# A change to a kernel

A Trainium2 kernel in raw Bass. Each change is traced through the code before it is run; then its result is given, and at the end why.

## The inputs

From the reference program:

~~~python
kernel_name = 'mk_flamingo_gated_d1_seqx_r4_92b591'
~~~

The reference program's inputs, by name, type and shape:

~~~text
x: float32 [8, 100, 1024]
ctx_4096: float32 [8, 361, 1024]
g_xattn: float32 [1]
g_ffn: float32 [1]
L0_ffn_W_gate: float32 [1024, 8]
L0_ffn_b_gate: float32 [8]
L0_ffn_W_e: float32 [8, 1024, 1024]
L0_ffn_b_e: float32 [8, 1024]
~~~

## The kernel

This version passes the check below. Parts that the changes do not touch are left out, as marked.

~~~python
from contextlib import ExitStack
import concourse.bass as bass
from concourse import mybir
F32 = mybir.dt.float32
F32R = mybir.dt.float32r
F16 = mybir.dt.float16
I32 = mybir.dt.int32
ALU = mybir.AluOpType
ACT = mybir.ActivationFunctionType
AX = mybir.AxisListType
P = 128
EPS = 1e-5
TOP_K = 2
# ... lines 14 to 18 left out
def gated_block(nc, x, ctx_rows, ctx_cols, g_xattn, g_ffn, w_gate, b_gate, w_e, b_e, out):
    B, Q, D = x.shape
    KV = ctx_rows.shape[1]
    E = w_gate.shape[2]
# ... lines 23 to 28 stand in the diff
    LAST = len(KV_T) - 1
    HALF_TOK = HALF_B * Q
# ... lines 31 to 34 left out
    assert out.shape[0] == N_TOK + 2 * P and H == D and E == KD == B and N_TOK < FAR
    ORDER = [(0, 0), (1, 0), (0, 1), (1, 1)] + [(e, h) for e in range(2, E) for h in range(HALVES)]
    PLACE = {t: n for n, t in enumerate(ORDER)}
# ... lines 38 to 40 left out
    with es:
        def sem(name):
            return es.enter_context(nc.semaphore(name))
        def sb(name, shape, dt=F32):
            return es.enter_context(nc.sbuf_tensor(name, shape, dt))
        hn_rows = nc.dram_tensor("hn_rows", [N_TOK, D], F32, kind="Internal").ap()
        def region(plan):
            stack = ExitStack()
            made = [stack.enter_context(nc.sbuf_tensor(name, shape, dt)) for name, shape, dt in plan]
            return stack, made
        ident = sb("ident", [P, P])
        before = sb("before", [Q, Q], F16)
        ones = sb("ones", [Q, Q], F16)
# ... lines 54 to 60 stand in the diff
        spare_row = [sb(f"spare_row{h}", [P, 1]) for h in range(HALVES)]
        spare_shift = [sb(f"spare_shift{h}", [P, 1]) for h in range(HALVES)]
        seed_bits = sb("seed_bits", [Q, 2], I32)
        lower_e = sb("lower_e", [Q, E, E])
        zero = sb("zero", [P, 256])
        wg = sb("wg", [P, KD, E])
        bg = sb("bg", [P, E])
# ... lines 68 to 74 left out
        dst_token = sb("dst_token", [P, COLS], I32)
        idx_over = sb("idx_over", [P, 2], I32)
# ... lines 77 to 83 stand in the diff
        guess = [sb(f"guess{j}", [Q, 2]) for j in range(NEWTON)]
        guess_sq = sb("guess_sq", [Q, 2])
        inv_std = sb("inv_std", [Q, 2])
        shift = sb("shift", [Q, 2])
        neg_max = sb("neg_max", [Q, 1])
# ... lines 89 to 98 stand in the diff
        skip = sb("skip", [Q, E])
        slot_skip = sb("slot_skip", [Q, E])
        slot_of = sb("slot_of", [Q, E])
        picked = sb("picked", [Q, TOP_K, E])
        slot_i = sb("slot_i", [Q, TOP_K], I32)
        slot_col_i = sb("slot_col_i", [Q, TOP_K], I32)
        slot_row_i = sb("slot_row_i", [Q, TOP_K], I32)
        slot_col = sb("slot_col", [Q, TOP_K])
        slot_row = sb("slot_row", [Q, TOP_K])
        at_row = sb("at_row", [Q, TOP_K, P], F16)
        tok_col = sb("tok_col", [Q, TOP_K, COLS], F16)
# ... lines 110 to 118 left out
        wl = [sb("wl0", [P, KD, H], F32R), None]
        xg = [sb(f"xg{t}", [P, D]) for t in range(2)]
# ... lines 121 to 133 stand in the diff
        stack.close()
        stack, (raw1,) = region([("raw1", [P, KD, H], F32)])
# ... lines 136 to 139 left out
        bias = [sb(f"bias{t}", [P, H]) for t in range(2)]
        over_rows = sb("over_rows", [P, D])
        xh_over = sb("xh_over", [P, KD, P], F32R)
        xl_over = sb("xl_over", [P, KD, P], F32R)
        raw = [raw0, raw1]
        kT = [kT0, kT1]
# ... lines 146 to 159 stand in the diff
        def y_ps(n):
# ... lines 161 to 166 stand in the diff
        s_x0 = [sem(f"x0_loaded{h}") for h in range(2)]
        s_x = [sem(f"x_loaded{b}") for b in range(1, B)]
        s_kT = [[sem(f"kT_loaded{p}{h}") for h in range(2)] for p in range(2)]
        s_ctx = [[sem(f"ctx_loaded{p}{h}") for h in range(2)] for p in range(2)]
        s_raw = [[sem(f"raw_loaded{p}_{k}") for k in range(KD)] for p in range(2)]
# ... lines 172 to 174 left out
        s_qn = sem("qn_ready")
        s_hn = sem("hn_ready")
# ... lines 177 to 182 stand in the diff
        s_pT = sem("probs_turned")
# ... lines 184 to 193 stand in the diff
        s_sum = sem("chosen_summed")
        s_count = sem("counts_ready")
# ... lines 196 to 243 left out
        def _(sp):
            def load_x(b):
                sp.dma_start(x_all[:, b, :], x[b, :, :]).then_inc(s_x[b - 1], 16)
            def load_keys(b):
                for h in range(2):
                    ks = slice(h * KD // 2, (h + 1) * KD // 2)
                    sp.dma_start(kT[b % 2][:, ks, :], ctx_cols[b, :, ks, :]).then_inc(s_kT[b % 2][h], 16)
            def load_weights(e, k):
                sp.dma_start(raw[e % 2][:, k, :], w_e[e, k * P:(k + 1) * P, :]).then_inc(s_raw[e % 2][k], 16)
            def load_bias(e):
# ... lines 254 to 259 stand in the diff
            load_x(2)
            load_x(3)
            sp.wait_ge(s_scores, 1)
            load_keys(2)
            load_x(4)
            for b in range(2, B):
                if b + 1 < B:
                    sp.wait_ge(s_scores, b)
# ... lines 268 to 272 left out
            sp.wait_ge(s_pT, B)
            for k in range(KD):
                load_weights(1, k)
            sp.wait_ge(s_hn, B)
            sp.wait_ge(s_hstore, 16 * B)
            load_bias(0)
            load_bias(1)
            for e in range(2, E):
                for k in range(KD):
                    sp.wait_ge(s_wfree, KD * (e - 2) + k + 1)
                    load_weights(e, k)
                sp.wait_ge(s_yev, PLACE[e - 2, 1] + 1)
                load_bias(e)
        @block.tensor
# ... lines 287 to 301 stand in the diff
                    mm = nc.tensor.matmul(score_ps, qT[:, k, :], kT[b % 2][:, k, :], start=(k == 0), stop=(k == KD - 1))
# ... lines 303 to 346 stand in the diff
                    mm = nc.tensor.matmul(rank_ps, ones[:, :], chosen_sum[b // HALF_B][:, :], start=False, stop=True)
                mm.then_inc(s_rank, 1)
            def counts(half):
                pe.wait_ge(s_sum, HALF_B * (half + 1))
                nc.tensor.matmul(count_ps, ones[:, :], chosen_sum[half][:, :], start=True, stop=True
                                 ).then_inc(s_count, 1)
            def slots(b):
                pe.wait_ge(s_tok_col, b + 1)
                if b == HALF_B:
                    pe.wait_ge(s_tokens, 1)
                for c in range(TOP_K):
                    mm = nc.tensor.matmul(slot_ps, at_row[:, c, :], tok_col[:, c, :], start=(b % HALF_B == 0 and c == 0),
                                          stop=(b % HALF_B == HALF_B - 1 and c == TOP_K - 1))
                mm.then_inc(s_slots, 1)
            def turn_rows(into, rows):
                for k in range(KD):
                    mm = nc.tensor.transpose(into[:, k * P:(k + 1) * P], rows[:, k * P:(k + 1) * P], ident[:, :])
                return mm
            def turn_tile(n):
                pe.wait_ge(s_gath[n % 2], 16 * (n // 2 + 1))
                if n == 1:
                    pe.wait_ge(s_h, B)
                if n >= 3:
                    pe.wait_ge(s_xl, n)
                turn_rows(xT_ps(n), xg[n % 2]).then_inc(s_xT, 1)
            HH, HL, LH = 0, 1, 2
            def multiply(high, low, p, k, into, products, first, last):
                for c in products:
                    rows, weights = ((high, wh[p]), (high, wl[p]), (low, wh[p]))[c]
                    for n in range(2):
                        mm = nc.tensor.matmul(into[:, n * HB:(n + 1) * HB], rows[:, k, :],
                                              weights[:, k, n * HB:(n + 1) * HB],
                                              start=(k == 0 and c == first), stop=(k == KD - 1 and c == last))
                return mm
            def tile(n, k, products=(HH, HL, LH), last=LH):
                return multiply(xh[n % 2], xl[n % 2], ORDER[n][0] % 2, k, y_ps(n), products, HH, last)
            def turn_over(over_before, j):
                pe.wait_ge(o_gath, 16 * (over_before + j) + 16)
                turn_rows(ps[1], over_rows).then_inc(o_xT, 1)
            def multiply_over(e, over_before, j):
# ... lines 387 to 389 left out
                for k in range(KD):
                    mm = multiply(xh_over, xl_over, e % 2, k, over_ps, (HH, HL, LH), HH, LH)
                mm.then_inc(o_mm, 1)
# ... lines 393 to 396 left out
            def overflow(e, over, over_before):
                with pe.If(over > 0):
                    multiply_over(e, over_before, 0)
                    with pe.If(over > 1):
                        with pe.Fori(1, OVER) as j:
                            with pe.If(over > j):
                                turn_over(over_before, j)
                                multiply_over(e, over_before, j)
# ... lines 405 to 457 stand in the diff
                if k == 3:
                    turn_tile(2)
# ... lines 460 to 463 left out
            mm.then_inc(s_mm, 1)
            for n in range(2, N_TILES):
# ... lines 466 to 475 left out
                for k in range(KD):
                    if half == 0:
                        pe.wait_ge(s_wl, KD * e + k + 1)
                    mm = tile(n, k)
                    if half == 1:
                        mm.then_inc(s_wfree, 1)
# ... lines 482 to 486 left out
                if half == 0:
                    mm.then_inc(s_mm, 1)
        @block.scalar
        def _(act):
            def normalise(dst, b, column_no, done):
                nc.scalar.activation(dst[:, :], x_all[:, b, :], ACT.Identity, bias=shift[:, column_no:column_no + 1],
                                     scale=inv_std[:, column_no:column_no + 1]).then_inc(done, 1)
            def normalise_query(b):
                act.wait_ge(s_xn, b + 1)
                if b > 0:
                    act.wait_ge(s_qT, 2 * b)
                normalise(qn, b, 1, s_qn)
# ... lines 499 to 525 stand in the diff
                nc.scalar.activation(wh[e % 2][:, k, :], raw[e % 2][:, k, :], ACT.Copy).then_inc(s_wh, 1)
            def split_rows(high, turned):
                return nc.scalar.activation(high[:, :, :].rearrange("p k m -> p (k m)"), turned[:, :], ACT.Copy)
            def split_tile(n):
                act.wait_ge(s_xT, n + 1)
                if n >= 2:
                    wait_multiplied(act, n - 2)
                split_rows(xh[n % 2], xT_ps(n)).then_inc(s_xh, 1)
# ... lines 534 to 539 left out
            def split_over(over_before, j):
                act.wait_ge(o_xT, over_before + j + 1)
                split_rows(xh_over, ps[1]).then_inc(o_xh, 1)
            def load_values(b):
                first, rows = KV_T[LAST]
# ... lines 545 to 572 stand in the diff
                    load_values(s + 1)
            normalise_hidden(B - 2)
# ... lines 575 to 588 stand in the diff
            over, over_before = overs(act, 0)
            with act.If(over > 0):
                split_over(over_before, 0)
            for n in range(2, N_TILES):
# ... lines 593 to 601 left out
                for k in early:
                    split_weights(w, k)
                if n + 1 < N_TILES:
                    split_tile(n + 1)
# ... lines 606 to 609 left out
                for k in late:
                    split_weights(w, k)
        @block.vector
        def _(dve):
            steps = [0]
            def link(ins):
                steps[0] += 1
                ins.then_inc(s_dve, 1)
                dve.wait_ge(s_dve, steps[0])
            def measure(b, column_no, h):
                nc_rows = x_all[:, b, h * 512:(h + 1) * 512]
                return nc.vector.bn_stats(stats[:, column_no, h, :], nc_rows)
            def measure_query(b):
                if b > 0:
                    dve.wait_ge(s_x[b - 1], 16)
                for h in range(2):
                    if b == 0:
                        dve.wait_ge(s_x0[h], 16)
                    last = measure(b, 1, h)
                return last
            def norm(call, last, first_col, end_col):
# ... lines 631 to 639 stand in the diff
                link(nc.vector.tensor_tensor(guess[0][:, cols].bitcast(I32), half_bits[:, cols], seed_bits[:, cols],
                                             ALU.add))
                for j in range(NEWTON):
                    r0 = guess[j][:, cols]
                    r1 = guess[j + 1][:, cols] if j + 1 < NEWTON else inv_std[:, cols]
                    link(nc.vector.tensor_tensor(guess_sq[:, cols], r0, r0, ALU.mult))
                    link(nc.vector.tensor_tensor(guess_sq[:, cols], guess_sq[:, cols], neg_half[:, cols], ALU.mult))
                    if j == NEWTON - 1 and call > 0:
                        dve.wait_ge(s_qn, min(call, B))
                        if call > 3:
# ... lines 650 to 662 stand in the diff
                    dve.wait_ge(s_tanh, 1)
                link(nc.vector.reciprocal(inv_sum[:, :], prob_sum[:, :]))
                nc.vector.tensor_tensor(coef[:, :], inv_sum[:, :], tgx[0:Q, :], ALU.mult).then_inc(s_coef, 1)
# ... lines 666 to 671 stand in the diff
                dve.wait_ge(s_h, b + 1)
            def measure_hidden(b):
# ... lines 674 to 692 stand in the diff
                if half == 1:
                    nc.vector.scalar_tensor_tensor(out=slot_skip[:, :], in0=rank_ps, scalar=float(P), in1=skip[:, :],
                                                   op0=ALU.is_ge, op1=ALU.mult)
                nc.vector.tensor_tensor(slot_of[:, :], rank_ps, expert_base[half][:, :], ALU.add
                                        ).then_inc(s_rank_read, 1)
                dve.wait_ge(s_rank_read, b + 1)
                if half == 1:
                    link(nc.vector.tensor_tensor(slot_of[:, :], slot_of[:, :], slot_skip[:, :], ALU.add))
                link(nc.vector.tensor_tensor(picked[:, :, :], slot_of[:, :].unsqueeze(1).to_broadcast([Q, TOP_K, E]),
                                             onehot[:, :, :], ALU.mult))
                with nc.allow_low_precision(reason="whole numbers below 2**13"):
                    link(nc.vector.tensor_reduce(slot_i[:, :], picked[:, :, :], AX.X, ALU.add))
                nc.vector.tensor_scalar(slot_col_i[:, :], slot_i[:, :], 7, None, ALU.logical_shift_right)
                link(nc.vector.tensor_scalar(slot_row_i[:, :], slot_i[:, :], P - 1, None, ALU.bitwise_and))
                nc.vector.tensor_copy(slot_col[:, :], slot_col_i[:, :])
                link(nc.vector.tensor_copy(slot_row[:, :], slot_row_i[:, :]))
                if b > 0:
                    dve.wait_ge(s_slots, b)
                for c in range(TOP_K):
                    nc.vector.tensor_scalar(at_row[:, c, :], iota_slot[:, :], slot_row[:, c:c + 1], None, ALU.is_equal)
                    last = nc.vector.tensor_scalar(tok_col[:, c, :], iota_col[:, :], slot_col[:, c:c + 1],
                                                   tok_far[:, b:b + 1], ALU.is_equal, ALU.mult)
                last.then_inc(s_tok_col, 1)
                if b % HALF_B == 0:
                    nc.vector.tensor_copy(chosen_sum[half][:, :], chosen[:, :]).then_inc(s_sum, 1)
                else:
                    dve.wait_ge(s_sum, b)
                    nc.vector.tensor_tensor(chosen_sum[half][:, :], chosen_sum[half][:, :], chosen[:, :], ALU.add
                                            ).then_inc(s_sum, 1)
            def name_tokens(half):
                dve.wait_ge(s_slots, HALF_B * (half + 1))
# ... lines 724 to 736 left out
                nc.vector.scalar_tensor_tensor(out=some(dst_token), in0=some(acc), scalar=spare_row[half][:, 0:1],
                                               in1=some(is_used), op0=ALU.add, op1=ALU.add).then_inc(s_tokens, 1)
# ... lines 739 to 741 left out
            def fill_table():
# ... lines 743 to 751 left out
                link(nc.vector.tensor_reduce(over_b[:, :], over_m[:, :, :], AX.X, ALU.add))
                nc.vector.tensor_copy(tile_table[:, 1, :], over_b[:, :]).then_inc(s_table, 1)
            def split_weights(e, k):
                dve.wait_ge(s_wh, KD * e + k + 1)
                nc.vector.tensor_tensor(wl[e % 2][:, k, :], raw[e % 2][:, k, :], wh[e % 2][:, k, :], ALU.subtract
                                        ).then_inc(s_wl, 1)
            def split_rows(low, high, turned):
                return nc.vector.tensor_tensor(low[:, :, :].rearrange("p k m -> p (k m)"), turned[:, :],
                                               high[:, :, :].rearrange("p k m -> p (k m)"), ALU.subtract)
            def split_tile(n):
                dve.wait_ge(s_xh, n + 1)
                split_rows(xl[n % 2], xh[n % 2], xT_ps(n)).then_inc(s_xl, 1)
            def finish(banks, e, dst, evacuated, n, ready):
                nc.vector.tensor_tensor(dst[:, :], banks[:, :], bias[e % 2][:, :], ALU.add).then_inc(evacuated, 1)
                dve.wait_ge(evacuated, n)
                nc.vector.tensor_scalar(dst[:, :], dst[:, :], 0.0, tgf_half[:, 0:1], ALU.max, ALU.mult
# ... lines 768 to 778 left out
            def split_over(over_before, j):
                dve.wait_ge(o_xh, over_before + j + 1)
                split_rows(xl_over, xh_over, ps[1]).then_inc(o_xl, 1)
            def evacuate_over(e, over_before, j):
                n = over_before + j
                dve.wait_ge(o_mm, n + 1)
# ... lines 785 to 803 stand in the diff
                    last = measure_query(s + 2)
                if s >= 1:
# ... lines 806 to 829 stand in the diff
            dve.wait_ge(s_hn, B)
            dve.wait_ge(s_tgf, 1)
# ... lines 832 to 837 left out
            for n in range(2, N_TILES):
# ... lines 839 to 852 left out
                for k in early:
                    split_weights(w, k)
                if n + 1 < N_TILES:
                    split_tile(n + 1)
# ... lines 857 to 860 left out
                for k in late:
                    split_weights(w, k)
            evacuate(N_TILES - 1)
        @block.gpsimd
        def _(pool):
            made = [0]
            g = nc.gpsimd
            def link(ins):
                made[0] += 1
                ins.then_inc(s_const0, 1)
            def count_up(t, pattern, base, channel):
                link(g.iota(t, pattern, base=base, channel_multiplier=channel, allow_small_or_imprecise_dtypes=True))
            link(g.memset(ident[:, :], 0.0))
            link(g.memset(before[:, :], 1.0))
            link(g.memset(lower_e[:, :, :], 1.0))
            link(g.iota(seed_bits[:, :], [[0, 2]], base=SEED_BITS, channel_multiplier=0))
            pool.wait_ge(s_const0, made[0])
            link(g.affine_select(out=ident[:, :], in_=ident[:, :], compare_op=ALU.not_equal, fill=1.0, base=0,
                                 pattern=[[-1, P]], channel_multiplier=1))
            link(g.affine_select(out=before[:, :], in_=before[:, :], compare_op=ALU.is_gt, fill=0.0, base=0,
                                 pattern=[[1, Q]], channel_multiplier=-1))
            link(g.affine_select(out=lower_e[:, :, :], in_=lower_e[:, :, :], compare_op=ALU.is_gt, fill=0.0, base=0,
# ... lines 883 to 889 stand in the diff
                count_up(expert_base[h][:, :], [[TILES_E * P, E]], h * (TILES_E - 1) * P, 0)
                count_up(spare_row[h][:, :], [[0, 1]], N_TOK + h * P, 1)
                count_up(spare_shift[h][:, :], [[0, 1]], FAR - N_TOK - h * P, -1)
            count_up(own_row[:, :], [[0, 1]], 0, 1)
            count_up(own_shift[:, :], [[0, 1]], FAR, -1)
            count_up(tok_far[:, :], [[Q, B]], -FAR, 1)
            pool.wait_ge(s_const0, made[0])
# ... lines 897 to 903 stand in the diff
            def store_normed(b):
                pool.wait_ge(s_hn, b + 1)
                g.dma_start(hn_rows[b * Q:(b + 1) * Q, :], hn[:, :]).then_inc(s_hnstore, 16)
            def gather(dst, idx, done, rows=hn_rows):
                g.indirect_dma_start(dst[:, :], None, rows, bass.IndirectOffsetOnAxis(idx, 0)).then_inc(done, 16)
# ... lines 909 to 914 left out
            def add_rows(rows, idx, added):
                g.indirect_dma_start(out, bass.IndirectOffsetOnAxis(idx, 0), rows[:, :], None,
                                     compute_op=ALU.add).then_inc(added, 16)
# ... lines 918 to 956 left out
            for s in range(1, B + 2):
                if s >= 2:
                    store_normed(s - 2)
                if s == 3:
# ... lines 961 to 967 stand in the diff
                    gather_tile(1)
# ... lines 969 to 993 left out
_INS = ["x", "ctx_4096", "g_xattn", "g_ffn", "L0_ffn_W_gate", "L0_ffn_b_gate", "L0_ffn_W_e", "L0_ffn_b_e"]
def kernel(**inputs):
    import numpy as np
# ... lines 997 to 1000 left out
    def give(name, a):
        a = np.ascontiguousarray(a)
        arrays[f"in_{name}"] = a
        args.append(nc.dram_tensor(f"in_{name}", a.shape, mybir.dt.from_np(a.dtype), kind="ExternalInput").ap())
    for name in _INS:
        a = np.asarray(inputs[name])
        if name == "L0_ffn_W_gate":
            a = a.reshape(-1, P, a.shape[1]).transpose(1, 0, 2)
# ... lines 1009 to 1015 stand in the diff
    r = run_bass_kernel_spmd(nc, [arrays], core_ids=[0])
    return r.results[0]["out_rows"][:b * q].reshape(b, q, d)
~~~

## The check

Each version is built for the chip and then run in the instruction-level simulator with its race detector on. The run must end, and the outputs must be finite and agree with the reference within bounds. A version can fail by a data race, a semaphore race, a deadlock, NaN or inf, wrong values, a read of memory that it has not written, or a refusal by the build. The simulator fills memory that was never written with NaN and refuses most reads of bytes that still belong to an earlier tile.

## Change 1, to the kernel above

~~~diff
--- before.py
+++ after.py
@@ -23,6 +23,8 @@
     H = w_e.shape[2]
     KD = D // P
     HB = H // 2
+    QE = Q + E
+    KVE = KV + E
     N_TOK = B * Q
     HALF_B = B // HALVES
     KV_T = [(a, min(P, KV - a)) for a in range(0, KV, P)]
@@ -54,7 +56,9 @@
         iota_slot = sb("iota_slot", [Q, P], F16)
         iota_col = sb("iota_col", [Q, COLS], F16)
         expert_base = [sb(f"expert_base{h}", [Q, E]) for h in range(HALVES)]
-        choice_no = sb("choice_no", [Q, TOP_K, E])
+        expert_no = sb("expert_no", [Q, TOP_K, E])
+        ones_f = sb("ones_f", [P, Q])
+        gate_sum = sb("gate_sum", [Q, E])
         tok_far = sb("tok_far", [Q, B])
         own_row = sb("own_row", [P, 1])
         own_shift = sb("own_shift", [P, 1])
@@ -77,7 +81,8 @@
         slot_acc = sb("slot_acc", [P, COLS])
         is_used = sb("is_used", [P, COLS])
         stats = sb("stats", [Q, 2, 2, 6])
-        mean_var = sb("mean_var", [Q, 2, 2])
+        mean_var = [sb(f"mean_var{r}", [Q, 2, 2]) for r in range(4)]
+        std = [sb(f"std{r}", [Q, 1]) for r in range(2)]
         var_eps = sb("var_eps", [Q, 2])
         neg_half = sb("neg_half", [Q, 2])
         half_bits = sb("half_bits", [Q, 2], I32)
@@ -89,10 +94,13 @@
         prob_sum = sb("prob_sum", [Q, 1])
         inv_sum = sb("inv_sum", [Q, 1])
         coef = sb("coef", [Q, 1])
+        from_query = [sb(f"from_query{r}", [Q, E]) for r in range(2)]
+        from_both = sb("from_both", [Q, E])
+        centred = sb("centred", [Q, E])
+        mean_gap = sb("mean_gap", [Q, 1])
         logit = sb("logit", [Q, E])
-        above = sb("above", [Q, E, E])
-        tied = sb("tied", [Q, E, E])
-        place = sb("place", [Q, E])
+        top = sb("top", [Q, E])
+        top_no = sb("top_no", [Q, E], mybir.dt.uint32)
         onehot = sb("onehot", [Q, TOP_K, E])
         chosen = sb("chosen", [Q, E], F16)
         chosen_sum = [sb(f"chosen_sum{h}", [Q, E], F16) for h in range(HALVES)]
@@ -121,13 +129,12 @@
         xh = [sb(f"xh{t}", [P, KD, P], F32R) for t in range(2)]
         xl = [sb(f"xl{t}", [P, KD, P], F32R) for t in range(2)]
         hn = sb("hn", [Q, D])
-        hnT = sb("hnT", [P, KD, Q])
         stack, (kT0, kT1, qT, probs, _) = region([
-            ("kT0", [P, KD, KV], F32), ("kT1", [P, KD, KV], F32), ("qT", [P, KD, Q], F32),
-            ("probs", [Q, KV], F32), ("gap0", [P, (32768 - 2 * KD * KV * 4 - KD * Q * 4 - KV * 4 - 32) // 4], F32)])
+            ("kT0", [P, KD, KVE], F32), ("kT1", [P, KD, KVE], F32), ("qT", [P, KD, QE], F32),
+            ("probs", [QE, KV], F32), ("gap0", [P, (32768 - 2 * KD * KVE * 4 - KD * QE * 4 - KV * 4 - 32) // 4], F32)])
         stack2, (ctx0, ctx1, probsT, qn, _) = region([
-            ("ctx0", [P, len(KV_T), D], F32), ("ctx1", [P, len(KV_T), D], F32), ("probsT", [P, len(KV_T), Q], F32),
-            ("qn", [Q, D], F32), ("gap1", [P, (32768 - 2 * len(KV_T) * D * 4 - len(KV_T) * Q * 4 - D * 4 - 32) // 4], F32)])
+            ("ctx0", [P, len(KV_T), D], F32), ("ctx1", [P, len(KV_T), D], F32), ("probsT", [P, len(KV_T), QE], F32),
+            ("qn", [Q, D], F32), ("gap1", [P, (32768 - 2 * len(KV_T) * D * 4 - len(KV_T) * QE * 4 - D * 4 - 32) // 4], F32)])
         stack3, (x_all,) = region([("x_all", [Q, B, D], F32)])
         stack3.close()
         stack2.close()
@@ -146,14 +153,13 @@
         ctx_t = [ctx0, ctx1]
         ps = [es.enter_context(nc.psum_tensor(f"ps{j}", [P, 2 * 512], F32)) for j in range(4)]
         att_ps = ps[0][0:Q, 0:D]
-        hT_ps = [ps[1][:, 0:512], ps[1][:, 512:1024]]
-        logit_ps = ps[1][0:Q, 512 + 400:512 + 400 + E]
+        gate_ps = ps[1][0:Q, 512:512 + E]
         qT_ps = [ps[2][:, 0:512], ps[1][:, 0:512]]
-        score_ps = ps[2][0:Q, 512:512 + KV]
+        score_ps = ps[2][0:QE, 512:512 + KVE]
         slot_ps = ps[3][:, 0:COLS]
-        probsT_ps = ps[3][:, 512:512 + len(KV_T) * Q]
-        rank_ps = ps[3][0:Q, 512 + 304:512 + 304 + E]
-        count_ps = ps[3][0:Q, 512 + 320:512 + 320 + E]
+        probsT_ps = ps[3][:, 512:512 + len(KV_T) * QE]
+        rank_ps = ps[3][0:Q, 512 + 328:512 + 328 + E]
+        count_ps = ps[3][0:Q, 512 + 344:512 + 344 + E]
         over_ps = ps[0]
         def xT_ps(n):
             return ps[(2, 0)[n]] if n < 2 else ps[1]
@@ -161,6 +167,10 @@
             return ps[(2, 0)[n]] if n < 2 else ps[3 if n % 2 == 0 else 2]
         s_const0 = sem("const_filled")
         s_const = sem("const_ready")
+        s_gate = sem("gate_loaded")
+        s_gate_sum = sem("gate_summed")
+        s_gate_read = sem("gate_sum_read")
+        s_gate_q = sem("gate_among_queries")
         s_params = sem("params_loaded")
         s_tanh = sem("tanh_ready")
         s_tgf = sem("tgf_half_ready")
@@ -177,6 +187,7 @@
         s_qT = sem("q_turned")
         s_qTe = sem("qT_ready")
         s_scores = sem("scores_ready")
+        s_keys = sem("key_parts_ready")
         s_negmax = sem("neg_max_ready")
         s_probs = sem("probs_ready")
         s_coef = sem("coef_ready")
@@ -184,10 +195,6 @@
         s_pTe = sem("probsT_ready")
         s_att = sem("attention_ready")
         s_h = sem("h_ready")
-        s_hT = sem("hn_turned")
-        s_hTe = sem("hnT_ready")
-        s_logit_ps = sem("logits_multiplied")
-        s_logit = sem("logits_read")
         s_chosen = sem("chosen_ready")
         s_rank = sem("ranks_ready")
         s_rank_read = sem("ranks_read")
@@ -254,6 +261,7 @@
                 sp.dma_start(bias[e % 2][:, :], b_e[e, :].partition_broadcast(P)).then_inc(s_bias[e % 2], 16)
             for h in range(2):
                 sp.dma_start(x_all[:, 0, h * 512:(h + 1) * 512], x[0, :, h * 512:(h + 1) * 512]).then_inc(s_x0[h], 16)
+            sp.dma_start(wg[:, :, :], w_gate).then_inc(s_gate, 16)
             load_keys(0)
             load_x(1)
             load_keys(1)
@@ -287,15 +295,20 @@
         def _(pe):
             def turn_queries(b):
                 pe.wait_ge(s_qn, b + 1)
-                if b >= 3:
-                    pe.wait_ge(s_hTe, 2 * (b - 2))
                 for g in range(2):
                     for j in range(4):
                         mm = nc.tensor.transpose(qT_ps[g][:, j * Q:(j + 1) * Q],
                                                  qn[:, (4 * g + j) * P:(4 * g + j + 1) * P], ident[0:Q, 0:Q])
                     mm.then_inc(s_qT, 1)
+            def sum_gate():
+                pe.wait_ge(s_gate, 16)
+                for k in range(KD):
+                    mm = nc.tensor.matmul(gate_ps, ones_f[:, :], wg[:, k, :], start=(k == 0), stop=(k == KD - 1))
+                mm.then_inc(s_gate_sum, 1)
             def scores(b):
                 pe.wait_ge(s_qTe, 2 * b + 2)
+                if b == 0:
+                    pe.wait_ge(s_gate_q, 1)
                 for k in range(KD):
                     if k % (KD // 2) == 0:
                         pe.wait_ge(s_kT[b % 2][k // (KD // 2)], 16 * (b // 2 + 1))
@@ -303,44 +316,33 @@
                 mm.then_inc(s_scores, 1)
             def turn_probs(b):
                 pe.wait_ge(s_probs, b + 1)
-                if b >= 3:
-                    pe.wait_ge(s_rank_read, b - 2)
+                if b >= 2:
+                    pe.wait_ge(s_rank_read, b - 1)
                 for a, (first, rows) in enumerate(KV_T):
-                    mm = nc.tensor.transpose(probsT_ps[0:rows, a * Q:(a + 1) * Q], probs[:, first:first + rows],
-                                             ident[0:Q, 0:Q])
+                    mm = nc.tensor.transpose(probsT_ps[0:rows, a * QE:(a + 1) * QE], probs[:, first:first + rows],
+                                             ident[0:QE, 0:QE])
                 mm.then_inc(s_pT, 1)
             def attend(b):
                 pe.wait_ge(s_pTe, b + 1)
                 if b > 0:
                     pe.wait_ge(s_h, b)
+                else:
+                    pe.wait_ge(s_gate_read, 1)
+                for a, (_, rows) in enumerate(KV_T):
+                    nc.tensor.matmul(gate_ps, probsT[0:rows, a, 0:Q], probsT[0:rows, a, Q:QE], start=(a == 0),
+                                     stop=(a == LAST))
                 for n in range(2):
                     for a, (_, rows) in enumerate(KV_T):
                         if n == 0 and a in (0, LAST):
                             pe.wait_ge(s_ctx[b % 2][a // LAST], 16 * (b // 2 + 1))
-                        mm = nc.tensor.matmul(att_ps[:, n * 512:(n + 1) * 512], probsT[0:rows, a, :],
+                        mm = nc.tensor.matmul(att_ps[:, n * 512:(n + 1) * 512], probsT[0:rows, a, 0:Q],
                                               ctx_t[b % 2][0:rows, a, n * 512:(n + 1) * 512],
                                               start=(a == 0), stop=(a == LAST))
                 mm.then_inc(s_att, 1)
-            def turn_hidden(b):
-                pe.wait_ge(s_hn, b + 1)
-                if b > 0:
-                    pe.wait_ge(s_logit, b)
-                for g in range(2):
-                    for j in range(4):
-                        mm = nc.tensor.transpose(hT_ps[g][:, j * Q:(j + 1) * Q],
-                                                 hn[:, (4 * g + j) * P:(4 * g + j + 1) * P], ident[0:Q, 0:Q])
-                    mm.then_inc(s_hT, 1)
-            def logits(b):
-                pe.wait_ge(s_hTe, 2 * b + 2)
-                if b == 0:
-                    pe.wait_ge(s_params, 64)
-                for k in range(KD):
-                    mm = nc.tensor.matmul(logit_ps, hnT[:, k, :], wg[:, k, :], start=(k == 0), stop=(k == KD - 1))
-                mm.then_inc(s_logit_ps, 1)
             def ranks(b):
                 first = b % HALF_B == 0
                 pe.wait_ge(s_chosen, b + 1)
-                pe.wait_ge(s_pTe, min(b + 3, B))
+                pe.wait_ge(s_pTe, min(b + 2, B))
                 mm = nc.tensor.matmul(rank_ps, before[:, :], chosen[:, :], start=True, stop=first)
                 if not first:
                     pe.wait_ge(s_sum, b)
@@ -405,53 +407,40 @@
                         pe.nop()
                     pe.nop()
             pe.wait_ge(s_const, 1)
+            sum_gate()
             turn_queries(0)
             for s in range(B):
                 scores(s)
-                if s >= 3:
-                    ranks(s - 3)
-                    if s == HALF_B + 3:
+                if s >= 2:
+                    ranks(s - 2)
+                    if s == HALF_B + 2:
                         counts(0)
-                if s >= 2:
-                    turn_hidden(s - 2)
                 if s >= 1:
                     attend(s - 1)
                 if s + 1 < B:
                     turn_queries(s + 1)
+                turn_probs(s)
                 if s >= 2:
-                    logits(s - 2)
-                turn_probs(s)
-                if s >= 3:
-                    slots(s - 3)
+                    slots(s - 2)
             turn_tile(0)
-            ranks(B - 3)
-            turn_hidden(B - 2)
+            ranks(B - 2)
             attend(B - 1)
-            logits(B - 2)
-            slots(B - 3)
             pe.wait_ge(s_wl, KD)
             pe.wait_ge(s_xl, 1)
             for k in range(KD):
                 mm = tile(0, k)
                 if k == 1:
                     turn_tile(1)
-                if k == 3:
-                    ranks(B - 2)
-                    turn_hidden(B - 1)
+                    slots(B - 2)
                 if k == 4:
-                    logits(B - 1)
-                if k == 5:
-                    slots(B - 2)
-                if k == 6:
                     ranks(B - 1)
             mm.then_inc(s_mm, 1)
+            slots(B - 1)
+            counts(1)
             pe.wait_ge(s_xl, 2)
             for k in range(KD):
                 pe.wait_ge(s_wh, KD + k + 1)
                 tile(1, k, (HH, LH), None)
-                if k == 1:
-                    slots(B - 1)
-                    counts(1)
             for k in range(KD):
                 pe.wait_ge(s_wl, KD + k + 1)
                 mm = tile(1, k, (HL,), HL)
@@ -499,27 +488,30 @@
             def normalise_hidden(b):
                 act.wait_ge(s_xn, b + 4)
                 if b > 0:
-                    act.wait_ge(s_hT, 2 * b)
                     act.wait_ge(s_hnstore, 16 * b)
                 normalise(hn, b, 0, s_hn)
-            def evacuate_turned(b, turned, banks, dst, done):
+            def evacuate_query(b):
                 for g in range(2):
-                    act.wait_ge(turned, 2 * b + g + 1)
-                    nc.scalar.activation(dst[:, 4 * g:4 * g + 4, :].rearrange("p k q -> p (k q)"),
-                                         banks[g][:, 0:4 * Q], ACT.Copy).then_inc(done, 1)
+                    act.wait_ge(s_qT, 2 * b + g + 1)
+                    nc.scalar.activation(qT[:, 4 * g:4 * g + 4, 0:Q],
+                                         qT_ps[g][:, 0:4 * Q].rearrange("p (k q) -> p k q", q=Q), ACT.Copy
+                                         ).then_inc(s_qTe, 1)
             def evacuate_probs(b):
                 act.wait_ge(s_pT, b + 1)
                 rows = KV_T[LAST][1]
-                nc.scalar.activation(probsT[:, 0:LAST, :].rearrange("p a q -> p (a q)"), probsT_ps[:, 0:LAST * Q],
+                nc.scalar.activation(probsT[:, 0:LAST, :].rearrange("p a q -> p (a q)"), probsT_ps[:, 0:LAST * QE],
                                      ACT.Copy)
-                nc.scalar.activation(probsT[0:rows, LAST, :], probsT_ps[0:rows, LAST * Q:(LAST + 1) * Q], ACT.Copy
+                nc.scalar.activation(probsT[0:rows, LAST, :], probsT_ps[0:rows, LAST * QE:(LAST + 1) * QE], ACT.Copy
                                      ).then_inc(s_pTe, 1)
             def exponentials(b):
                 act.wait_ge(s_negmax, b + 1)
                 if b > 0:
+                    act.wait_ge(s_pT, b)
                     act.wait_ge(s_coef, b)
-                    act.wait_ge(s_pT, b)
-                nc.scalar.activation(probs[:, :], score_ps, ACT.Exp, bias=neg_max[:, :], accum_out=prob_sum[:, :]
+                first = Q // 32 * 32
+                nc.scalar.activation(probs[first:QE, :], score_ps[first:QE, 0:KV], ACT.Copy).then_inc(s_keys, 1)
+                act.wait_ge(s_keys, b + 1)
+                nc.scalar.activation(probs[0:Q, :], score_ps[0:Q, 0:KV], ACT.Exp, bias=neg_max[:, :], accum_out=prob_sum[:, :]
                                      ).then_inc(s_probs, 1)
             def split_weights(e, k):
                 act.wait_ge(s_raw[e % 2][k], 16 * (e // 2 + 1))
@@ -545,28 +537,28 @@
                 act.dma_start(ctx_t[b % 2][:, 0:LAST, :], ctx_rows[b, 0:first, :].rearrange("(a p) d -> p a d", p=P)
                              ).then_inc(s_ctx[b % 2][0], 16)
                 act.dma_start(ctx_t[b % 2][0:rows, LAST, :], ctx_rows[b, first:KV, :]).then_inc(s_ctx[b % 2][1], 16)
+            act.wait_ge(s_gate, 16)
+            nc.scalar.activation(qT[:, :, Q:QE], wg[:, :, :], ACT.Copy).then_inc(s_gate_q, 1)
             normalise_query(0)
             load_values(0)
-            evacuate_turned(0, s_qT, qT_ps, qT, s_qTe)
+            evacuate_query(0)
             normalise_query(1)
             load_values(1)
-            act.wait_ge(s_params, 64)
+            act.wait_ge(s_params, 48)
             nc.scalar.activation(tgx[:, :], gx[:, :], ACT.Tanh).then_inc(s_tanh, 1)
             nc.scalar.activation(tgf[:, :], gf[:, :], ACT.Tanh).then_inc(s_tanh, 1)
             act.wait_ge(s_tanh, 2)
             nc.scalar.mul(tgf_half[:, :], tgf[:, :], 1.0 / TOP_K).then_inc(s_tgf, 1)
             for s in range(B):
+                if 1 <= s and s + 1 < B:
+                    normalise_query(s + 1)
                 if s >= 2:
                     normalise_hidden(s - 2)
-                if 1 <= s and s + 1 < B:
-                    normalise_query(s + 1)
                 exponentials(s)
                 for k in FIRST_CHUNKS.get(s, ()):
                     split_weights(0, k)
-                if s >= 2:
-                    evacuate_turned(s - 2, s_hT, hT_ps, hnT, s_hTe)
                 if s + 1 < B:
-                    evacuate_turned(s + 1, s_qT, qT_ps, qT, s_qTe)
+                    evacuate_query(s + 1)
                 evacuate_probs(s)
                 if 1 <= s and s + 1 < B:
                     act.wait_ge(s_att, s)
@@ -575,14 +567,11 @@
             for k in FIRST_CHUNKS[B]:
                 split_weights(0, k)
             split_tile(0)
-            evacuate_turned(B - 2, s_hT, hT_ps, hnT, s_hTe)
             act.wait_ge(s_att, B)
             split_weights(1, 0)
-            split_weights(1, 1)
+            split_tile(1)
             normalise_hidden(B - 1)
-            split_tile(1)
-            evacuate_turned(B - 1, s_hT, hT_ps, hnT, s_hTe)
-            for k in range(2, KD):
+            for k in range(1, KD):
                 split_weights(1, k)
             split_tile(2)
             act.wait_ge(s_table, 1)
@@ -631,9 +620,9 @@
                 cols = slice(first_col, end_col)
                 link(last)
                 for c in range(first_col, end_col):
-                    last = nc.vector.bn_aggr(mean_var[:, c, :], stats[:, c, :, :])
+                    last = nc.vector.bn_aggr(mean_var[call % 4][:, c, :], stats[:, c, :, :])
                 link(last)
-                link(nc.vector.tensor_scalar(var_eps[:, cols], mean_var[:, cols, 1], EPS, None, ALU.add))
+                link(nc.vector.tensor_scalar(var_eps[:, cols], mean_var[call % 4][:, cols, 1], EPS, None, ALU.add))
                 nc.vector.tensor_scalar(neg_half[:, cols], var_eps[:, cols], -0.5, None, ALU.mult)
                 link(nc.vector.tensor_scalar(half_bits[:, cols], var_eps[:, cols].bitcast(I32), 1, -1,
                                              ALU.logical_shift_right, ALU.bitwise_xor))
@@ -650,13 +639,18 @@
                             dve.wait_ge(s_hn, call - 3)
                     link(nc.vector.scalar_tensor_tensor(out=r1, in0=guess_sq[:, cols], scalar=1.5, in1=r0,
                                                         op0=ALU.add, op1=ALU.mult))
-                nc.vector.scalar_tensor_tensor(out=shift[:, cols], in0=mean_var[:, cols, 0], scalar=-1.0,
+                nc.vector.scalar_tensor_tensor(out=shift[:, cols], in0=mean_var[call % 4][:, cols, 0], scalar=-1.0,
                                                in1=inv_std[:, cols], op0=ALU.mult, op1=ALU.mult).then_inc(s_xn, 1)
+                if end_col == 2:
+                    nc.vector.tensor_tensor(std[call % 2][:, :], var_eps[:, 1:2], inv_std[:, 1:2], ALU.mult)
+            def query_part(b):
+                dve.wait_ge(s_scores, b + 1)
+                nc.vector.tensor_scalar(from_query[b % 2][:, :], score_ps[0:Q, KV:KVE], std[b % 2][:, 0:1], None,
+                                        ALU.mult)
             def row_max(b):
-                dve.wait_ge(s_scores, b + 1)
                 if b > 0:
                     dve.wait_ge(s_probs, b)
-                nc.vector.tensor_reduce(neg_max[:, :], score_ps, AX.X, ALU.max, negate=True).then_inc(s_negmax, 1)
+                nc.vector.tensor_reduce(neg_max[:, :], score_ps[0:Q, 0:KV], AX.X, ALU.max, negate=True).then_inc(s_negmax, 1)
             def coefficient(b):
                 dve.wait_ge(s_probs, b + 1)
                 if b == 0:
@@ -666,6 +660,8 @@
             def add_attention(b):
                 dve.wait_ge(s_coef, b + 1)
                 dve.wait_ge(s_att, b + 1)
+                nc.vector.scalar_tensor_tensor(out=from_both[:, :], in0=gate_ps, scalar=coef[:, 0:1],
+                                               in1=from_query[b % 2][:, :], op0=ALU.mult, op1=ALU.add)
                 rows = x_all[:, b, :]
                 nc.vector.scalar_tensor_tensor(out=rows, in0=att_ps, scalar=coef[:, 0:1], in1=rows,
                                                op0=ALU.mult, op1=ALU.add).then_inc(s_h, 1)
@@ -674,19 +670,17 @@
                 measure(b, 0, 0)
                 return measure(b, 0, 1)
             def choose(b):
-                dve.wait_ge(s_logit_ps, b + 1)
-                other = logit[:, :].unsqueeze(1).to_broadcast([Q, E, E])
-                own = logit[:, :].unsqueeze(2).to_broadcast([Q, E, E])
-                nc.vector.tensor_tensor(logit[:, :], logit_ps, bg[0:Q, :], ALU.add).then_inc(s_logit, 1)
-                dve.wait_ge(s_logit, b + 1)
-                nc.vector.tensor_tensor(above[:, :, :], other, own, ALU.is_gt)
-                link(nc.vector.tensor_tensor(tied[:, :, :], other, own, ALU.is_equal))
-                link(nc.vector.tensor_tensor(tied[:, :, :], tied[:, :, :], lower_e[:, :, :], ALU.mult))
-                link(nc.vector.tensor_tensor(above[:, :, :], above[:, :, :], tied[:, :, :], ALU.add))
-                link(nc.vector.tensor_reduce(place[:, :], above[:, :, :], AX.X, ALU.add))
-                nc.vector.tensor_scalar(chosen[:, :], place[:, :], float(TOP_K), None, ALU.is_lt).then_inc(s_chosen, 1)
-                nc.vector.tensor_tensor(onehot[:, :, :], place[:, :].unsqueeze(1).to_broadcast([Q, TOP_K, E]),
-                                        choice_no[:, :, :], ALU.is_equal)
+                now, then = mean_var[(b + 3) % 4], mean_var[b % 4]
+                link(nc.vector.tensor_tensor(mean_gap[:, :], then[:, 1, 0:1], now[:, 0, 0:1], ALU.subtract))
+                link(nc.vector.scalar_tensor_tensor(out=centred[:, :], in0=gate_sum[:, :], scalar=mean_gap[:, 0:1],
+                                                    in1=from_both[:, :], op0=ALU.mult, op1=ALU.add))
+                link(nc.vector.scalar_tensor_tensor(out=logit[:, :], in0=centred[:, :], scalar=inv_std[:, 0:1],
+                                                    in1=bg[0:Q, :], op0=ALU.mult, op1=ALU.add))
+                link(nc.vector.max(out=top[:, :], in_=logit[:, :]))
+                link(nc.vector.max_index(out=top_no[:, :], in_max=top[:, :], in_values=logit[:, :]))
+                link(nc.vector.tensor_tensor(onehot[:, :, :], top_no[:, 0:TOP_K].unsqueeze(2).to_broadcast([Q, TOP_K, E]),
+                                             expert_no[:, :, :], ALU.is_equal))
+                nc.vector.tensor_tensor(chosen[:, :], onehot[:, 0, :], onehot[:, 1, :], ALU.add).then_inc(s_chosen, 1)
             def locate(b):
                 half = b // HALF_B
                 dve.wait_ge(s_rank, b + 1)
@@ -785,19 +779,20 @@
                 finish(over_ps, e, over_rows, o_yev, n + 2, o_y)
             dve.wait_ge(s_const, 1)
             norm(0, measure_query(0), 1, 2)
+            dve.wait_ge(s_gate_sum, 1)
+            nc.vector.tensor_copy(gate_sum[:, :], gate_ps).then_inc(s_gate_read, 1)
             norm(1, measure_query(1), 1, 2)
             for s in range(B):
-                if s == HALF_B + 3:
+                if s == HALF_B + 2:
                     name_tokens(0)
-                if s >= 3:
-                    choose(s - 3)
+                query_part(s)
                 row_max(s)
                 if s >= 1:
                     coefficient(s - 1)
-                if s >= 3:
-                    if s == HALF_B + 3:
+                if s >= 2:
+                    if s == HALF_B + 2:
                         count_first_half()
-                    locate(s - 3)
+                    locate(s - 2)
                 for k in FIRST_CHUNKS.get(s, ()):
                     split_weights(0, k)
                 if s + 2 < B:
@@ -806,24 +801,21 @@
                     add_attention(s - 1)
                     last = measure_hidden(s - 1)
                 norm(s + 2, last, 0 if s >= 1 else 1, 2 if s + 2 < B else 1)
-            choose(B - 3)
+                if s >= 1:
+                    choose(s - 1)
             coefficient(B - 1)
             for k in FIRST_CHUNKS[B]:
                 split_weights(0, k)
             split_tile(0)
-            locate(B - 3)
+            locate(B - 2)
             add_attention(B - 1)
             norm(B + 2, measure_hidden(B - 1), 0, 1)
-            choose(B - 2)
-            split_weights(1, 0)
-            locate(B - 2)
+            choose(B - 1)
             split_tile(1)
-            choose(B - 1)
-            split_weights(1, 1)
             locate(B - 1)
             name_tokens(1)
             fill_table()
-            for k in range(2, KD):
+            for k in range(KD):
                 split_weights(1, k)
             split_tile(2)
             dve.wait_ge(s_hstore, 16 * B)
@@ -883,7 +875,8 @@
                                  pattern=[[1, E], [-1, E]], channel_multiplier=0))
             link(g.memset(ones[:, :], 1.0))
             link(g.memset(zero[:, :], 0.0))
-            count_up(choice_no[:, :, :], [[1, TOP_K], [0, E]], 0, 0)
+            count_up(expert_no[:, :, :], [[0, TOP_K], [1, E]], 0, 0)
+            link(g.memset(ones_f[:, :], 1.0))
             count_up(iota_slot[:, :], [[1, P]], 0, 0)
             count_up(iota_col[:, :], [[1, COLS]], 0, 0)
             for h in range(HALVES):
@@ -897,7 +890,6 @@
             pool.nop().then_inc(s_const, 1)
             for p, t in ((g_xattn, gx), (g_ffn, gf), (b_gate, bg)):
                 g.dma_start(t[:, :], p.partition_broadcast(P)).then_inc(s_params, 16)
-            g.dma_start(wg[:, :, :], w_gate).then_inc(s_params, 16)
             def store_hidden(b):
                 pool.wait_ge(s_h, b + 1)
                 g.dma_start(out[b * Q:(b + 1) * Q, :], x_all[:, b, :]).then_inc(s_hstore, 16)
@@ -961,7 +953,7 @@
                     for t in range(HALVES):
                         rows = out[N_TOK + t * P:N_TOK + (t + 1) * P, :].rearrange("p (a d) -> p a d", d=256)
                         g.dma_start(rows, zero[:, :].unsqueeze(1).to_broadcast([P, D // 256, 256])).then_inc(s_zero, 16)
-                if s == HALF_B + 3:
+                if s == HALF_B + 2:
                     pool.wait_ge(s_tokens, 1)
                     pool.wait_ge(s_hnstore, 16 * HALF_B)
                     gather_tile(0)
@@ -1009,7 +1001,10 @@
         give(name, a)
         if name == "ctx_4096":
             b, kv, d = a.shape
-            give("ctx_cols", a.transpose(0, 2, 1).reshape(b, d // P, P, kv).transpose(0, 2, 1, 3))
+            cols = a.transpose(0, 2, 1).reshape(b, d // P, P, kv).transpose(0, 2, 1, 3)
+            gate = np.asarray(inputs["L0_ffn_W_gate"])
+            gate = np.broadcast_to(gate.reshape(-1, P, gate.shape[1]).transpose(1, 0, 2), cols.shape[:3] + gate.shape[1:])
+            give("ctx_cols", np.concatenate([cols, gate], axis=3))
     b, q, d = inputs["x"].shape
     out = nc.dram_tensor("out_rows", [b * q + 2 * P, d], F32, kind="ExternalOutput").ap()
     gated_block(nc, *args, out)
~~~

### Trace

1. Hunks in order.
 - `QE = Q + E`, `KVE = KV + E` are added.
 - `choice_no` gives way to `expert_no`, `ones_f`, `gate_sum`. `mean_var` becomes four buffers and `std` two. `from_query`(2), `from_both`, `centred`, `mean_gap`, `top`, `top_no` arrive; `above`, `tied`, `place`, `hnT` go.
 - kT, qT and probsT widen by E, probs gains E rows, and the gap tensors shrink.
 - PSUM: `gate_ps` sits in ps[1] bank 1, `score_ps` is QE x KVE, `probsT_ps` is wider, and `rank_ps`/`count_ps` move to 328/344.
 - Semaphores: `s_gate`, `s_gate_sum`, `s_gate_read`, `s_gate_q`, `s_keys` in; `s_hT`, `s_hTe`, `s_logit_ps`, `s_logit` out.
 - SP loads `wg`. PE gets `sum_gate` and a gate product in `attend`, loses `turn_hidden`/`logits`, and `ranks`/`slots` lag 2 instead of 3.
 - ACT fills qT's gate columns and copies the key rows of probs. DVE has `query_part` and a new `choose`. Pool gathers at HALF_B+2. The host appends the gate to ctx_cols.

2. Sizes. `measure` takes two halves of 512, so D=1024 and E=KD=B=8, HALF_B=4. Old offsets 400 (after 4*Q) and 304 (after len(KV_T)*Q) suggest Q=100 and three KV tiles. Then QE=108 and probsT_ps takes 324 columns, below 328. Rank is 328..335 and count 344..351, all in one bank. score_ps needs KVE at most 392 columns. gap0 at KV=384 is 32768-25088-3456-1536-32=2656 bytes. gap1 is 32768-24576-1296-4096-32=2768 bytes. Both are positive. The qT growth (256 bytes) and kT growth (256 each) are multiples of 32, and probsT grows 96, so alignment residues are unchanged. Removing hnT saves 3200 bytes, more than the small tensors add.

3. Is the algebra right? Scores of row q, column KV+e give qn·W. Rows Q+e give W·key. `probs[96:108]` receives raw copies; Exp then overwrites 0:100, so rows 100..107 hold W·ctx. After the transpose, `probsT[..., 0:Q]` against `probsT[..., Q:QE]` sums p*(ctx·W). With std = var_eps*inv_std, `from_both` = coef*att·W + (x-mean_x)·W. `mean_gap` = mean_x-mean_h times sum W gives (h-mean_h)·W. Times inv_std plus bg is the old logit. The host's `gate.shape[1:]` is evaluated on the original (D,E), giving (E,), and the (P,KD,E) layout matches cols.

4. Do rotating buffers hold the right trip? `norm(s+2)` treats query s+2 and hidden s-1, so hidden b is call b+3 and query b is call b. `choose(b)` follows call b+3; mean_var[b%4] is next written by call b+4. For b=0: calls 0 and 3. For b=7: calls 7 and 10, buffers 3 and 2. std[s%2] is written in call s, read by `query_part(s)`, and rewritten by call s+2 at the end of trip s. For s=7, call 7 runs in trip 5 with end_col 2. from_query[b%2] is read in trip b+1 and rewritten in trip b+2. All correct.

5. DVE read-after-write without waits: the Trainium skill's VectorE page warns that DRAIN does not protect it. The std write is unlinked, but for s=0 the links of norm(1) stand before `query_part(0)`; later ones have a whole trip. `from_both` is followed by norm's links. `choose` links each producer. onehot is linked before the final add; `chosen` reaches locate through s_chosen and s_rank. This closes.

6. gate_ps: `sum_gate` waits s_gate and s_const; ones_f is memset before the pool wait that releases s_const. DVE copies after s_gate_sum; `attend(0)` waits s_gate_read. For b>0, `pe.wait_ge(s_h, b)` follows the from_both read on the FIFO Vector queue. Its bank has no other group; qT_ps[1] is ps[1] bank 0. turn_tile(2) takes ps[1] after turn_tile(1) waited s_h 8.

7. qT_ps and qT without the s_hTe wait: `scores(b-1)` waited s_qTe 2b, so the ACT reads are over before `turn_queries(b)` writes. qT's gate columns are written once, before s_gate_q, which scores(0) awaits. ACT rewrites qT columns 0:Q for s+1 after s_negmax s+1, hence after scores(s).

8. score_ps is read by DVE (`query_part`, `row_max`), then by ACT after s_negmax. No same-bank overlap exists. scores(s+1) waits for s_qTe, issued by ACT after both ACT reads. probs: the copy waits s_pT b, Exp waits s_keys b+1, PE waits s_probs. The copy starts at partition 96 on both sides.

9. ps[3] bank 1. In trip s, `ranks(s-2)` waits s_pTe s, covering the evacuation of s-1. `turn_probs(s)` waits s_rank_read s-1, covering the rank read of s-2. In trip 6, `counts(0)` is read by count_first_half before locate(4), which gives s_rank_read 5 that turn_probs(6) awaits. At b=4 ranks has no s_sum wait, but s_chosen 5 follows locate(3). The tail `ranks(6)` waits s_pTe 8; `ranks(7)` waits s_chosen 8 after locate(6). Except for `counts(0)`, which follows `ranks(4)` before its result is read, each call's writes start after the bank's former contents have been consumed.

10. Deadlock, middle trip s=4. PE: scores(4), ranks(2) needs s_chosen 3 from choose(2) at the end of DVE trip 3. That needs attend(2) in PE trip 3 and norm(5) with s_qn 5 and s_hn 2, both from ACT trip 3. ACT trip 4: normalise_query(5) needs s_xn 6 from DVE trip 3 and s_qT 10 from turn_queries(4) in PE trip 3. locate(2) needs s_slots 2 from slots(1), PE trip 3. No cycle. Early: norm(1) needs s_qn 1, norm(2) needs s_qn 2, both before ACT's loop.

11. Half switch, trip 6: name_tokens(0) needs s_slots 4 from slots(3) in PE trip 5. slots(4) waits s_tokens 1. Pool has stored hidden 4 before it waits for s_tokens. ACT's hidden 4 had waited s_hnstore 64, so that count belongs only to stores 0..3.

12. Tail. DVE: split_tile(0), locate(6), add_attention(7), norm(10) with s_hn 7 from ACT's normalise_hidden(6), choose(7), split_tile(1), locate(7). PE: ranks(6), attend(7), tile 0 with turn_tile(1) on s_h 8, slots(6), then ranks(7). ACT's split_tile(1) before normalise_hidden(7) needs only s_xT 2. PE's slots(7) precedes the s_xl 2 wait, and its s_tok_col 8 comes from locate(7), whose s_rank 8 is already issued. name_tokens(1) then finds s_slots 8. No cycle.

13. Reused regions: raw1 loads after s_pT 8, which follows every PE read of kT, qT and probs. The tensors of lines 136-139 are left out; the s_att 8 waits of ACT and DVE stay before weight 1 work. hn is now guarded by s_hnstore alone, and only the store reads it.

14. Operands. from_both has one PSUM input. `max` and `max_index` see exactly 8 values, with uint32 indices. The skill says integer operands are converted, so the comparison of top_no with fp32 expert_no is exact. chosen takes 0 or 1 in F16. bg: `s_params` 48 is all three loads, carried to DVE by s_tanh in coefficient(0), before choose(0).

15. Remaining risk is numerical: the rearranged logit rounds differently, and a near tie between second and third could flip. NEWTON is not shown, but fp32 error leaves only a small chance over 800 tokens. The riskiest access is the gate_ps rewrite in attend, closed by `pe.wait_ge(s_h, b)` and `pe.wait_ge(s_gate_read, 1)`. No fault was found; a pass is forecast.

Verdict before the run: it passes the check (chance of passing: 82 in 100).

### Result

The version passed the check. It also gave the right result on a Trainium2 chip.

## Why change 1 passed

A near version failed with a data race:

~~~text
PsumBankConflict: PSUM bank conflict (core 0): Activation READ(ps2) and the earlier DVE READ(ps2) both use PSUM bank 5, partitions 96-127, and nothing orders them: the earlier instruction is DVE instruction #39 and engine Activation is only synchronized with DVE instructions through #36.
[cut]
~~~

From that version to this one (the hunks that bear on the fault; 3 others are left out):

~~~diff
--- before.py
+++ after.py
@@ -510,13 +505,11 @@
                                      ).then_inc(s_pTe, 1)
             def exponentials(b):
-                act.wait_ge(s_scores, b + 1)
+                act.wait_ge(s_negmax, b + 1)
                 if b > 0:
                     act.wait_ge(s_pT, b)
+                    act.wait_ge(s_coef, b)
                 first = Q // 32 * 32
                 nc.scalar.activation(probs[first:QE, :], score_ps[first:QE, 0:KV], ACT.Copy).then_inc(s_keys, 1)
                 act.wait_ge(s_keys, b + 1)
-                act.wait_ge(s_negmax, b + 1)
-                if b > 0:
-                    act.wait_ge(s_coef, b)
                 nc.scalar.activation(probs[0:Q, :], score_ps[0:Q, 0:KV], ACT.Exp, bias=neg_max[:, :], accum_out=prob_sum[:, :]
                                      ).then_inc(s_probs, 1)
@@ -651,12 +644,12 @@
                 if end_col == 2:
                     nc.vector.tensor_tensor(std[call % 2][:, :], var_eps[:, 1:2], inv_std[:, 1:2], ALU.mult)
+            def query_part(b):
+                dve.wait_ge(s_scores, b + 1)
+                nc.vector.tensor_scalar(from_query[b % 2][:, :], score_ps[0:Q, KV:KVE], std[b % 2][:, 0:1], None,
+                                        ALU.mult)
             def row_max(b):
-                dve.wait_ge(s_scores, b + 1)
                 if b > 0:
                     dve.wait_ge(s_probs, b)
                 nc.vector.tensor_reduce(neg_max[:, :], score_ps[0:Q, 0:KV], AX.X, ALU.max, negate=True).then_inc(s_negmax, 1)
-            def query_part(b):
-                nc.vector.tensor_scalar(from_query[b % 2][:, :], score_ps[0:Q, KV:KVE], std[b % 2][:, 0:1], None,
-                                        ALU.mult).then_inc(s_from_query, 1)
             def coefficient(b):
                 dve.wait_ge(s_probs, b + 1)
@@ -793,6 +786,6 @@
                 if s == HALF_B + 2:
                     name_tokens(0)
+                query_part(s)
                 row_max(s)
-                query_part(s)
                 if s >= 1:
                     coefficient(s - 1)
~~~

The weakest place is `score_ps`, read by two engines in one trip. DVE reads rows 0:100 in `query_part` and `row_max`. ACT copies rows 96:108 and then takes the Exp of 0:100. All four reads touch partitions 96-127 of bank 5, the second bank of `ps2`. The rule, from the Trainium skill's PSUM page and the message alike: two engines may not be in one bank and quadrant unordered, reads against reads included.

This version holds because `exponentials` opens with `act.wait_ge(s_negmax, b + 1)`. `query_part(s)`, which has no increment, stands before `row_max(s)` on the strict FIFO Vector queue, so the `s_negmax` increment covers both DVE reads.

The near version began `exponentials` with `act.wait_ge(s_scores, b + 1)` and waited for `s_negmax` only after the copy. Its message has an Activation read of `ps2` ordered only through DVE #36 against DVE #39. The Activation read is likely the key-row copy, and #39 likely `row_max` or `query_part`. There `query_part` also followed `row_max`, so the later `s_negmax` wait did not cover it before Exp either; for b > 0 the `s_coef` wait did, since `coefficient(s - 1)` stands behind `query_part(s)`, so only the Exp of trip 0 was left open by the printed waits. That second pair is not named by the message (not run separately).

The trace in hindsight. The forecast was right. Step 8 decided it: DVE reads first, "then by ACT after s_negmax". It gave the order but did not spell out that `query_part` is covered by standing before `row_max`; step 15 ranked `gate_ps` as riskier instead. The result settles step 15's doubt about near ties for the check's inputs, and the cycle questions of steps 10 to 12. Step 2 took Q=100 and three KV tiles from the old offsets, step 13 left lines 136-139 unseen, and step 15 estimated the rounding risk without NEWTON.

To carry over. When a change adds a PSUM read on one engine beside another engine's reads, compare bank and 32-partition quadrant, not rows. Check that the wait goes back, directly or through further waits, to an increment from the last of the other engine's reads, from a compute instruction or drain queued behind it, or from any instruction behind such a drain, since a read without its own increment is covered only by one queued behind it.
